# A change to a kernel

A Trainium2 kernel in raw Bass. Each change is traced through the code before it is run; then its result is given, and at the end why.

## The inputs

The reference program's inputs, by name, type and shape:

~~~text
x: float32 [8, 100, 256]
ctx_512: float32 [8, 361, 128]
L0_attn_Wk: float32 [256, 256]
L0_attn_bk: float32 [256]
L0_attn_Wv: float32 [256, 1024]
L0_attn_bv: float32 [1024]
L0_attn_Wf: float32 [1024, 256]
L0_attn_bf: float32 [256]
L0_xattn_Wq: float32 [256, 256]
L0_xattn_bq: float32 [256]
L0_xattn_Wk: float32 [128, 256]
L0_xattn_bk: float32 [256]
L0_xattn_Wv: float32 [128, 256]
L0_xattn_bv: float32 [256]
L0_ffn_W_shared: float32 [256, 256]
L0_ffn_b_shared: float32 [256]
L0_ffn_W_experts: float32 [8, 256, 256]
L0_ffn_b_experts: float32 [8, 256]
L0_ffn_W_router: float32 [8, 256]
L0_ffn_b_router: float32 [8]
L1_attn_w_qkv: float32 [768, 256]
L1_attn_w_proj: float32 [256, 256]
L1_attn_b_proj: float32 [256]
L1_xattn_Wq: float32 [256, 256]
L1_xattn_bq: float32 [256]
L1_xattn_Wk: float32 [128, 256]
L1_xattn_bk: float32 [256]
L1_xattn_Wv: float32 [128, 256]
L1_xattn_bv: float32 [256]
L1_xattn_Wo: float32 [256, 256]
L1_xattn_bo: float32 [256]
L1_ffn_centroids: float32 [8, 256]
L1_ffn_routing_bias: float32 [8]
L1_ffn_Wfc_r: float32 [8, 1024, 256]
L1_ffn_Wproj_r: float32 [8, 256, 1024]
L1_ffn_Wfc_sh: float32 [2, 1024, 256]
L1_ffn_Wproj_sh: float32 [2, 256, 1024]
L2_attn_w_qkv: float32 [256, 768]
L2_attn_b_qkv: float32 [768]
L2_attn_w_proj: float32 [256, 256]
L2_attn_b_proj: float32 [256]
L2_xattn_Wq: float32 [256, 1024]
L2_xattn_Wk: float32 [128, 1024]
L2_xattn_Wv: float32 [128, 1024]
L2_xattn_Wo: float32 [1024, 256]
L2_xattn_bo: float32 [256]
L2_ffn_w1_w: float32 [1024, 256]
L2_ffn_w1_s: float32 [1024]
L2_ffn_w2_w: float32 [1024, 256]
L2_ffn_w2_s: float32 [1024]
L2_ffn_h1_w: float32 [1024, 1024]
L2_ffn_h1_s: float32 [1024]
L2_ffn_h2_w: float32 [1024, 1024]
L2_ffn_h2_s: float32 [1024]
L2_ffn_w3_w: float32 [256, 1024]
L2_ffn_w3_s: float32 [256]
L3_attn_Wq: float32 [256, 256]
L3_attn_Wk: float32 [256, 64]
L3_attn_Wv: float32 [256, 64]
L3_attn_Wo: float32 [256, 256]
L3_xattn_Wq: float32 [256, 256]
L3_xattn_Wkv: float32 [512, 128]
L3_xattn_Wo: float32 [256, 256]
L3_ffn_gru_w_ih: float32 [3072, 256]
L3_ffn_gru_w_hh: float32 [3072, 1024]
L3_ffn_expr_w: float32 [1024, 256]
L3_ffn_ctx_w: float32 [1024, 256]
L3_ffn_ctx_b: float32 [1024]
L3_ffn_gate_w: float32 [8, 512, 256]
L3_ffn_up_w: float32 [8, 512, 256]
L3_ffn_down_w: float32 [8, 256, 512]
L3_ffn_shared_gate_w: float32 [512, 256]
L3_ffn_shared_up_w: float32 [512, 256]
L3_ffn_shared_down_w: float32 [256, 512]
~~~

## The kernel

This version passes the check below. Parts that the changes do not touch are left out, as marked.

~~~python
from contextlib import ExitStack, contextmanager
import numpy as np
import concourse.bass as bass
from concourse import mybir
F32 = mybir.dt.float32
I32 = mybir.dt.int32
ACT = mybir.ActivationFunctionType
ALU = mybir.AluOpType
AX = mybir.AxisListType.X
B, S, D, E = 8, 100, 256, 8
T = B * S
P = 128
C = D // P
NK, KR, KC = 361, 121, 3
NKP = KR * KC
CTX = 128
H = 16
HD = D // H
F1, E1 = 1024, 10
F2 = 1024
# ... lines 21 to 26 stand in the diff
def packing(*items):
# ... lines 28 to 34 left out
WA, WA_N = packing(
# ... lines 36 to 53 left out
AT_FW2 = 27900
AT_PJ3 = 31996
AT_FW = 34300
AT_WORK2 = 38396
AT_W12 = 39304
# ... lines 59 to 70 left out
class Count:
    def __init__(self, eng, sems):
        self.eng, self.sems = eng, sems
        self.before, self.now = dict(d_evac=2, a_evac=2), {}
        self.lap, self.per, self.parity = None, {}, {"d": 0, "a": 0}
    def add(self, key, n=1):
        self.now[key] = self.now.get(key, 0) + n
        return self.now[key]
# ... lines 79 to 86 left out
    def wait(self, key, n):
        self.eng.wait_ge(self.sems[key], self.value(key, n))
# ... lines 89 to 102 left out
        self.now, self.lap, self.per = {}, None, {}
def build(nc, dram, out):
    with ExitStack() as ctx:
        def sb(name, shape):
            return ctx.enter_context(nc.sbuf_tensor(name, shape, F32))
        def scratch(name, shape):
            return nc.dram_tensor(name, shape, F32, kind="Internal").ap()
        X = sb("X", [S, B * D])
        XN = sb("XN", [S, B * D])
        XNT = sb("XNT", [P, C, T])
        const = sb("const_sb", [P, CONST_N])
        arena = sb("arena", [P, ARENA])
# ... lines 115 to 118 left out
        small = sb("small", [S, 16, B, E])
# ... lines 120 to 123 left out
        peaks2 = sb("peaks2", [S, 3, 4, 2])
# ... lines 125 to 132 stand in the diff
            at, n = pack[name]
# ... lines 134 to 140 left out
        ident, ones, ones8 = cst("ident"), cst("ones"), cst("ones8")[0:1, :]
# ... lines 142 to 153 left out
        def block_of(at_, *dims):
            n_ = int(np.prod(dims))
# ... lines 156 to 169 stand in the diff
        pair_y = block_of(AT_PAIRS + 3328, 2, D)
# ... lines 171 to 187 left out
        g0 = 30720
        def gru(n):
            nonlocal g0
            a = arena[:, g0:g0 + n]
            g0 += n
# ... lines 193 to 204 stand in the diff
        xw_out = gru(2 * 3072).rearrange("p (i n) -> p i n", i=2)
        cb = gru(1024)
# ... lines 207 to 222 stand in the diff
            if start is not None:
# ... lines 224 to 293 left out
        assert 7168 <= at - B * NKP and at <= AT_WC, at
        names = (
# ... lines 296 to 309 stand in the diff
        RING = {"d": 4, "a": 6}
        MARK = {}
# ... lines 312 to 318 left out
        def before(table, ph, i, own=0):
# ... lines 320 to 328 left out
        def columns_of(b, n=1):
# ... lines 330 to 341 left out
        EXACT = ((0, 121), (121, 241), (241, 361))
# ... lines 343 to 353 left out
        def _(pe):
# ... lines 355 to 362 left out
            def full(ring, last):
                last.then_inc(sem[ring + "_full"], 1)
                n.add(ring + "_full")
# ... lines 366 to 371 left out
            def tokens(ring, parts, cols, bias=None):
                u, k = open_unit(ring)
                for i, (a, b) in enumerate(parts):
                    last = nc.tensor.matmul(u[0:S, 0:cols], a, b, start=i == 0, stop=bias is None and i == len(parts) - 1)
                if bias is not None:
                    last = nc.tensor.matmul(u[0:S, 0:cols], ones[0:1, 0:S], bias, start=False, stop=True)
                full(ring, last)
                return k
            passed = {}
            def wait(name, value):
                if passed.get(name, 0) < value:
                    pe.wait_ge(sem[name], value)
                    passed[name] = value
# ... lines 385 to 743 left out
            def stream(ph):
                for i in range(-3, items_of(ph) + 2):
# ... lines 746 to 748 left out
                    past, later = kind_of(ph, i - 1), kind_of(ph, i + 2)
# ... lines 750 to 812 left out
            def all_features(ring, parts, half):
                u, k = open_unit(ring)
                for i, (w, x) in enumerate(parts):
                    last = nc.tensor.matmul(u[:, 0:HALF], w, x[:, half * HALF:(half + 1) * HALF],
                                            start=i == 0, stop=i == len(parts) - 1)
                full(ring, last)
                return k
            def down(hid, w, chunks):
                for b in range(B):
                    tokens("d", [(hid[:, f, b * S:(b + 1) * S], w[:, f, :]) for f in range(chunks)], D)
            def router_rows(w):
                u, _ = open_unit("d")
                for b in range(B):
                    for kk in range(C):
                        last = nc.tensor.matmul(u[0:S, b * E:(b + 1) * E], XNT[:, kk, b * S:(b + 1) * S], w[:, kk, :],
# ... lines 828 to 836 left out
            def sort_pairs(stage):
# ... lines 838 to 840 left out
                for b in range(B - 1):
                    later = u[0:S, (b + 1) * E:B * E].rearrange("p (b e) -> p b e", e=E)
# ... lines 843 to 880 left out
            pe.wait_ge(sem["l_shared"], 16)
# ... lines 882 to 885 left out
            pe.wait_ge(sem["l_shared"], 32)
# ... lines 887 to 923 left out
            pe.wait_ge(sem["l_w3"], 32)
            down(h0T, w3, 8)
            pe.wait_ge(sem["l_wc"], 16)
            pe.wait_ge(sem["l_ctxs"], 48)
# ... lines 928 to 942 stand in the diff
            pe.wait_ge(sem["l_cw"], 32)
            pe.wait_ge(sem["zeroed"], 1)
# ... lines 945 to 950 left out
                                        start=False, stop=True, skip_group_check=True)
# ... lines 952 to 957 stand in the diff
                for ub in blocks:
                    for j in range(4):
                        last = nc.tensor.matmul(banks[32 * j:32 * j + 32, 2 * c + i, 0:384].rearrange("p (g n) -> p g n", g=3),
# ... lines 961 to 963 left out
            pe.wait_ge(sem["l_whh"], 16 * 32)
            with pe.Fori(0, S // 2) as t:
                for i in range(2):
                    pe.wait_ge(sem["h_turned"], 4 * t + 2 * i + 1)
                    gates(i, 0, (0, 1, 2, 3), opens=True)
                    gates(i, 1, (0, 1), opens=True)
                    pe.wait_ge(sem["h_turned"], 4 * t + 2 * i + 2)
# ... lines 971 to 984 stand in the diff
                    u, k = open_unit(ring)
# ... lines 986 to 1004 left out
            pe.wait_ge(sem["l_up%d" % shared_slot], load_of(1, shared_slot))
# ... lines 1006 to 1012 left out
            for t in range(PAIR_TILES + 1):
# ... lines 1014 to 1016 left out
                    ups.append(gated_up(t))
                if t >= 1:
                    gated_down(t - 1, ups[t - 1])
            pe.wait_ge(sem["l_held"], 16)
            down(h3, held_down, 4)
        @block.scalar
        def _(act):
            n = Count(act, sem)
            def take():
                n.next("a_full")
                bank = RING["a"] + n.parity["a"]
                n.parity["a"] ^= 1
                n.add("a_evac")
                return banks[:, bank, :]
            def evac(dst, rows, cols, func=ACT.Copy, scale=1.0):
                nc.scalar.activation(dst, like(dst, take()[0:rows, 0:cols]), func, scale=scale).then_inc(sem["a_evac"], 1)
# ... lines 1033 to 1036 left out
            def evacuate(dst, rows, cols, *key, func=ACT.Copy, bias=0.0, scale=1.0):
                u, evac_ = taken(*key)
                nc.scalar.activation(dst, u[0:rows, 0:cols], func, bias=bias, scale=scale).then_inc(sem[evac_], 1)
            def group_work(ph, i, r):
                qA = mem[ph].get("qA")
                for s, kind in enumerate(KINDS[ph]):
                    for g in range(2):
# ... lines 1044 to 1048 left out
                        if kind == "band" and (at_, r) == (0, 3):
                            u, evac_ = taken(ph, s, g, "v")
                            dst = vS[0:S, 4 * g:4 * g + 4, :].rearrange("p b (j e) -> p b j e", j=4)[:, :, :, 0:HD]
# ... lines 1052 to 1203 left out
            def turned_all():
                for b in range(B):
                    evac(XNT[:, :, b * S:(b + 1) * S], P, 2 * S)
# ... lines 1207 to 1227 left out
            for f in range(8):
                for half in range(2):
                    if 2 * f + half >= 2:
                        n.wait("d_evac", gated + 2 * f + half - 1)
                    u = take()
                    nc.scalar.activation(silu2[:, half, :], u[:, 0:HALF], ACT.Silu, scale=s2[:, 0, f:f + 1]
                                         ).then_inc(sem["a_evac"], 1)
            for i in range(16):
                dst = h1T if i < 8 else h0T
                for half in range(2):
                    u = take()
                    nc.scalar.activation(dst[:, i % 8, half * HALF:(half + 1) * HALF], u[:, 0:HALF], ACT.Gelu,
                                         scale=s2[:, 2 + i // 8, i % 8:i % 8 + 1]).then_inc(sem["a_evac"], 1)
# ... lines 1241 to 1253 stand in the diff
                    for c in range(2):
                        k = 2 * i + c + 1
                        us = slice(c * P, (c + 1) * P)
                        act.wait_ge(sem["pre"], 4 * t + k)
                        nc.scalar.activation(rz[:, c, :], pre[:, c, :], ACT.Sigmoid).then_inc(sem["rz_done"], 1)
# ... lines 1259 to 1270 stand in the diff
            gated = n.got("d_evac")
            def gated_features(i):
                u = take()
                if i >= 2:
                    n.wait("d_evac", gated + i - 1 + (1 if i >= 4 else 0))
                nc.scalar.activation(silu3[:, i % 2, :], u[:, 0:HALF], ACT.Silu).then_inc(sem["a_evac"], 1)
            for i in range(2):
                gated_features(i)
            n.wait("gate_d", n.add("gate_d"))
            nc.scalar.activation(small[:, 12, :, 0], small[:, 11, :, 0], ACT.Exp).then_inc(sem["gate_e"], 1)
# ... lines 1281 to 1286 left out
        def _(dve):
            n = Count(dve, sem)
            steps = [0]
            def step(ins):
                steps[0] += 1
                ins.then_inc(sem["v_step"], 1)
                dve.wait_ge(sem["v_step"], steps[0])
            def settle():
                step(nc.vector.memset(idle[:, 0:1], 0.0))
            signals = [1]
            def signal(key, by=1):
                signals[0] += 1
                nc.vector.memset(idle[:, signals[0]:signals[0] + 1], 0.0).then_inc(sem[key], by)
# ... lines 1300 to 1308 left out
            def take():
                n.next("d_full")
                bank = RING["d"] + n.parity["d"]
                n.parity["d"] ^= 1
                n.add("d_evac")
                return banks[:, bank, :]
            def emptied(last):
                last.then_inc(sem["d_evac"], 1)
# ... lines 1317 to 1320 left out
            def evac(dst, rows, cols):
                emptied(nc.vector.tensor_copy(dst, like(dst, take()[0:rows, 0:cols])))
# ... lines 1323 to 1583 left out
            nc.vector.memset(stats[:, :, :], 0.0).then_inc(sem["d_evac"], 2)
            nc.vector.memset(small[:, :, :, :], 0.0).then_inc(sem["a_evac"], 2)
            nc.vector.memset(banks[:, 6:8, 4 * S:416], 0.0).then_inc(sem["psum_set"], 1)
            settle()
            dve.wait_ge(sem["l_x"], 16)
# ... lines 1589 to 1609 left out
            def phase_over():
                signal("phase")
# ... lines 1612 to 1644 left out
            def shared_rows(then=None):
                for b in range(B):
                    xs = X[:, b * D:(b + 1) * D]
                    emptied(nc.vector.tensor_tensor(xs, xs, take()[0:S, 0:D], ALU.add))
                    if then is not None:
                        own()
                        then(b)
                own()
            def pair_tiles(stage):
                def turned(t):
                    dve.wait_ge(sem["xt_full"], stage * PAIR_TILES + t + 1)
                    nc.vector.tensor_copy(pair_xT[:, t % 2].rearrange("p k t -> p (k t)"), banks[:, t % 2, 0:D]).then_inc(sem["xt_evac"], 1)
                turned(0)
                for t in range(PAIR_TILES + 1):
# ... lines 1659 to 1664 left out
                    if t >= 1:
                        k = t - 1
                        u = take()
                        if k >= 2:
# ... lines 1669 to 1675 stand in the diff
                        for b in range(2 * g, 2 * g + 2):
# ... lines 1677 to 1682 stand in the diff
            sort_tables()
            dve.wait_ge(sem["l_rb"], 32)
            u = take()
# ... lines 1686 to 1688 left out
            n.wait("d_evac", n.got("d_evac"))
# ... lines 1690 to 1712 left out
            dve.wait_ge(sem["l_w3"], 32)
# ... lines 1714 to 1721 left out
            phase_over()
            norm_all()
            step(nc.vector.memset(mean[:, :, :], 0.0))
            n.wait("a_evac", n.got("a_evac"))
            for kk in range(C):
# ... lines 1727 to 1737 stand in the diff
                    own()
                    step(nc.vector.memset(xin[:, :, :, :], 0.0))
# ... lines 1740 to 1796 stand in the diff
            step(nc.vector.tensor_scalar(t(2), dots[:, 0], 1e-12, None, ALU.max))
            step(nc.vector.reciprocal(t(3), t(2)))
            step(nc.vector.tensor_tensor(t(4), dots[:, 0], t(3), ALU.mult))
# ... lines 1800 to 1802 left out
            step(nc.vector.reciprocal(t(5), t(4)))
# ... lines 1804 to 1829 stand in the diff
                n.next("a_evac")
                emptied(nc.vector.tensor_tensor(h3[:, i // 2, i % 2 * HALF:i % 2 * HALF + HALF], take()[:, 0:HALF], silu3[:, i % 2, :], ALU.mult))
# ... lines 1832 to 1834 left out
            shares(B)
# ... lines 1836 to 1843 stand in the diff
            def step(ins):
                steps[0] += 1
                ins.then_inc(sem["g_step"], 1)
                pool.wait_ge(sem["g_step"], steps[0])
# ... lines 1848 to 1929 left out
        def _(sp):
            def load(dst, name, s, n=16):
                sp.dma_start(dst, dram[name]).then_inc(sem[s], n)
# ... lines 1933 to 1937 left out
            def row_of(name):
                at_, n_ = WA[name]
# ... lines 1940 to 1960 left out
            for b in range(B):
                _, _, evac_, value = unit_of(("A", "pv", 3 * B + b))
                sp.wait_ge(sem[evac_], value)
                sp.dma_start(turned_rows[b], XNT[:, :, columns_of(b)]).then_inc(sem["o_turn"], 16)
# ... lines 1965 to 1969 left out
            fcs = dram["fc"].rearrange("(e p) n -> e p n", e=E1)
# ... lines 1971 to 1979 stand in the diff
            sp.dma_start(arena[:, 0:WB_USED], dram["WB"][:, 0:WB_USED]).then_inc(sem["l_wb"], 16)
# ... lines 1981 to 1984 left out
            sp.dma_start(mem["B"]["ctx"], ctx_rows).then_inc(sem["l_ctxs"], 16)
            sp.wait_ge(sem["l_wb"], 48)
            sp.dma_start(arena[16:17, WB["wo"][0]:WB["wo"][0] + D], bias_of("r_bo")).then_inc(sem["l_wb"], 16)
            def expert_of(t):
                return sp.value_load(tiles_i[0:1, t:t + 1], min_val=0, max_val=E - 1)
            def load_up(stage, t):
                if t == 1 and stage == 0:
                    sp.wait_ge(sem["a_full"], MARK["shared1_up"])
                if t == shared_slot and stage == 1:
                    sp.wait_ge(sem["d_full"], MARK["shared3_up"])
# ... lines 1995 to 2001 stand in the diff
                    sp.wait_ge(sem["d_full"], MARK["shared1_down"])
# ... lines 2003 to 2009 stand in the diff
                    sp.wait_ge(sem["xt_full"], stage * PAIR_TILES + t - 2)
# ... lines 2011 to 2031 left out
            gus = dram["gu"].rearrange("(e p) n -> e p n", e=E3)
            dns = dram["dn"].rearrange("(e p) n -> e p n", e=E3)
# ... lines 2034 to 2043 left out
                sp.dma_start(mem["C"]["ctx"], ctx_rows).then_inc(sem["l_ctxs"], 16)
# ... lines 2045 to 2056 left out
            for i in range(16):
                if i >= 4:
                    sp.wait_ge(sem["a_evac"], MARK["slots"][i - 4])
# ... lines 2060 to 2062 left out
            sp.wait_ge(sem["phase"], 4)
            load(arena[:, 24576:30720], "wih", "l_gru")
# ... lines 2065 to 2113 stand in the diff
                sp.dma_start(out[4 * g:4 * g + 4].rearrange("b s d -> s b d"), X[:, 4 * g * D:4 * g * D + 4 * D].rearrange("s (b d) -> s b d", b=4)
# ... lines 2115 to 2151 left out
def layouts(a):
# ... lines 2153 to 2195 left out
    return dict(
        const=pack(CONST, CONST_N, constants()), x=a["x"], ctxT=context.reshape(B * CTX, NKP),
        WA=pack(WA, WA_N, wa), WB=pack(WB, WB_N, wb), WC=pack(WC, WC_N, wc),
# ... lines 2199 to 2205 left out
        ew=rows_first(t("expr_w").T), gu=np.concatenate(gate_up, 0),
        dn=stack(list(t("down_w")) + [t("shared_down_w")]))
def kernel(**inputs):
# ... lines 2209 to 2212 left out
    dram = {name: nc.dram_tensor(name, m.shape, F32, kind="ExternalInput").ap() for name, m in arrays.items()}
# ... lines 2214 to 2216 left out
~~~

## The check

Each version is built for the chip and then run in the instruction-level simulator with its race detector on. The run must end, and the outputs must be finite and agree with the reference within bounds. A version can fail by a data race, a semaphore race, a deadlock, NaN or inf, wrong values, a read of memory that it has not written, or a refusal by the build. The simulator fills memory that was never written with NaN and refuses most reads of bytes that still belong to an earlier tile.

## Change 1, to the kernel above

~~~diff
--- before.py
+++ after.py
@@ -21,6 +21,10 @@
 F3, E3 = 512, 9
 G, ED = 1024, 128
 HALF = T // 2
+LAP = 10
+LAPS = S // LAP
+ROWS = LAP * B
+STEPS_IN_TILE = P // B
 TILES = -(-T // P)
 EPS = 1e-5
 MASKED = -1e30
@@ -125,8 +129,10 @@
         rbias = sb("rbias", [S, E])
         banks = ctx.enter_context(nc.psum_tensor("banks", [P, 8, 512], F32))
         turned = scratch("turned", (B, D * S))
-        history = scratch("history", (B, S, G))
-        xw = scratch("xw", (T, 3 * G))
+        history = scratch("history", (S, B, G))
+        xw = scratch("xw", ((S + 2) * B, 3 * G))
+        shown = scratch("shown", (T, G))
+        score_rows = scratch("score_rows", (T, E))
         pair_rows = scratch("pair_rows", (PAIR_TILES * P, D))
         pair_outs = scratch("pair_outs", (PAIR_TILES * P, D))
         def cut(pack, base, name, *dims):
@@ -156,14 +162,15 @@
             names_ = "abc"[:len(dims)]
             a = arena[:, at_:at_ + n_]
             return a if len(dims) == 1 else a.rearrange("p (%s) -> p %s" % (" ".join(names_), " ".join(names_)), **dict(zip(names_[:-1], dims)))
-        up_at = (AT_W12, AT_FW, AT_FW2)
-        down_at = (AT_W12 + 2048, AT_FW + 2048, AT_PJ3)
-        up_w = [block_of(a_, 2, 1024) for a_ in up_at]
-        gate_up_w = [block_of(a_, 2, 2, 512) for a_ in up_at]
-        held_down = block_of(AT_PJ3 + 1024, 4, D)
+        up_at = ((AT_W12, AT_FW, AT_FW2), (0, 3072, 6144))
+        down_at = ((AT_W12 + 2048, AT_FW + 2048, AT_PJ3), (2048, 5120, 8192))
+        held_at = 9216
+        up_w = [block_of(a_, 2, 1024) for a_ in up_at[0]]
+        gate_up_w = [block_of(a_, 2, 2, 512) for a_ in up_at[1]]
+        held_down = block_of(held_at, 4, D)
         shared_slot = PAIR_TILES % 3
-        small_down_w = [block_of(a_, 4, D) for a_ in down_at]
-        down_w = [block_of(a_, 8, D) for a_ in down_at]
+        down_w = [block_of(a_, 8, D) for a_ in down_at[0]]
+        small_down_w = [block_of(a_, 4, D) for a_ in down_at[1]]
         pair_x = block_of(AT_PAIRS, 3, D)
         pair_xT = block_of(AT_PAIRS + 768, 2, C, P)
         pair_h = block_of(AT_PAIRS + 1280, 2, 8, P)
@@ -193,12 +200,15 @@
             return a
         h = gru(512).rearrange("p (i n) -> p i n", i=2)
         hT = gru(512).rearrange("p (i n) -> p i n", i=2)
+        pre_at = g0
         pre = gru(512).rearrange("p (c n) -> p c n", c=2)
         rz = gru(512).rearrange("p (c n) -> p c n", c=2)
         omz = gru(256)
         zh = gru(256)
         cand = gru(256)
         t1 = gru(256)
+        pre_on = arena[:, pre_at:g0]
+        assert g0 - pre_at == 2048
         mean = gru(64).rearrange("p (k q) -> p k q", k=2)
         warm = gru(8)
         xin = gru(2 * 768).rearrange("p (i g n) -> p i g n", i=2, g=3)
@@ -207,16 +217,17 @@
         assert g0 <= ARENA, g0
         cw = xw_out[:, 1, 0:2048].rearrange("p (k g) -> p k g", k=2)
         wih_flat = arena[:, 24576:30720].rearrange("p (k n) -> p k n", k=2)
-        ew = arena[:, 0:2048].rearrange("p (k g) -> p k g", k=2)
-        R = arena[0:S, 2048:2048 + 2 * G].rearrange("p (i g) -> p i g", i=2)
-        ex = arena[0:S, 4096:4096 + G]
-        prod = arena[0:S, 5120:5120 + G]
-        dots = arena[0:S, 6144:6144 + 3 * B * E].rearrange("p (q b e) -> p q b e", q=3, b=B)
-        gram = arena[0:S, 6400:6400 + 512].rearrange("p (b q) -> p b q", b=B)
-        gsq = arena[0:S, 6912:6912 + 512].rearrange("p (b q) -> p b q", b=B)
-        pen = arena[0:S, 7424:7424 + 16]
-        h3 = arena[:, 8192:8192 + 3200].rearrange("p (f t) -> p f t", f=4)
-        silu3 = arena[:, 12288:12288 + 800].rearrange("p (r t) -> p r t", r=2)
+        ew = pre_on.rearrange("p (k g) -> p k g", k=2)
+        seen = arena[0:ROWS, 24576:25600]
+        expr = arena[0:ROWS, 25600:26624]
+        prod = arena[0:ROWS, 26624:28672].rearrange("p (i g) -> p i g", i=2)
+        gram = arena[0:ROWS, 28672:29312].rearrange("p (c q) -> p c q", c=LAPS)
+        gsq = arena[0:ROWS, 29312:29952].rearrange("p (c q) -> p c q", c=LAPS)
+        dots = arena[0:ROWS, 29952:30192].rearrange("p (q c e) -> p q c e", q=3, c=LAPS)
+        pen = arena[0:S, 30192:30208]
+        tabs = arena[0:ROWS, 14300:15260].rearrange("p (i c e) -> p i c e", i=12, c=LAPS)
+        h3 = arena[:, 10240:13440].rearrange("p (f t) -> p f t", f=4)
+        silu3 = arena[:, 13440:14240].rearrange("p (r t) -> p r t", r=2)
         at = 0
         def room(n, start=None):
             nonlocal at
@@ -296,14 +307,14 @@
             "d_full", "d_evac", "a_full", "a_evac",
             "xn", "root_in", "root_out", "gate_d", "gate_e", "turn0", "turn1", "v_step", "a_step", "silu", "phase", "raw",
             "gates0", "gates1", "pre", "rz_done", "n_in", "n_done", "h_new", "h_turned", "xw0", "xw1", "l_x0", "l_x1", "l_whh",
-            "pen_in", "R_used", "zeroed",
+            "pen_in", "seen_used", "expr_used", "scored", "zeroed",
             "m_full0", "m_full1", "m_evac0", "m_evac1", "sc_full", "sc_free", "t_full", "t_masked", "t_free", "t_free_d", "ln", "known", "rotated", "set_open", "set_done", "y_set", "psum_set", "g_step", "peaks", "scaled", "divided", "gelu", "gates_ready", "doubled",
             "l_ctxs", "l_wo", "l_wa0", "l_small",
             "picked", "placed", "tiles_known", "zero_set", "xt_full", "xt_evac", "y_ready",
             "l_zero", "l_sorted", "l_held", "l_up0", "l_up1", "l_up2", "l_down0", "l_down1", "l_down2", "l_shared",
             "l_px0", "l_px1", "l_px2", "l_py0", "l_py1", "l_back0", "l_back1", "l_back2", "l_back3",
             "l_const", "l_x", "l_wa", "l_wb", "l_wc", "l_rb", "l_w2", "l_s0", "l_s1",
-            "l_s2", "l_s3", "l_w3", "l_gru", "l_cw", "l_h0", "l_h1", "l_gu", "l_dn", "l_ew", "l_R0", "l_R1",
+            "l_s2", "l_s3", "l_w3", "l_gru", "l_cw", "l_h0", "l_h1", "l_gu", "l_dn", "l_ew", "l_seen", "l_expr", "l_pad", "l_score",
             "o_turn", "l_out")
         sem = {name: ctx.enter_context(nc.semaphore(name)) for name in names}
         block = ctx.enter_context(nc.Block())
@@ -928,15 +939,19 @@
             pe.wait_ge(sem["l_wo"], 16 * 24)
             stream("C")
             turn_all()
-            def input_gates(i):
+            def by_step(kk, i):
+                steps_ = slice(STEPS_IN_TILE * i, min(STEPS_IN_TILE * (i + 1), S))
+                return XNT[:, kk, :].rearrange("p (b s) -> p s b", b=B)[:, steps_, :]
+            def token_products(i, w, units):
                 rows = min(P, T - i * P)
-                for q in range(6):
+                for q in range(units):
                     ring = "ad"[q % 2]
                     u, k = open_unit(ring)
                     for kk in range(C):
-                        last = nc.tensor.matmul(u[0:rows, :], XNT[:, kk, i * P:i * P + rows], wih_flat[:, kk, 512 * q:512 * q + 512],
-                                                start=kk == 0, stop=kk == C - 1)
+                        last = nc.tensor.matmul(u[0:rows, :], by_step(kk, i), w[:, kk, 512 * q:512 * q + 512], start=kk == 0, stop=kk == C - 1)
                     full(ring, last)
+            def input_gates(i):
+                token_products(i, wih_flat, 6)
             MARK["xw"] = {key: n.value(key, n.got(key)) for key in ("d_evac", "a_evac")}
             pe.wait_ge(sem["l_gru"], 16)
             input_gates(0)
@@ -952,6 +967,9 @@
             full("d", last)
             for i in range(1, TILES):
                 input_gates(i)
+            pe.wait_ge(sem["l_ew"], 16)
+            for i in range(TILES):
+                token_products(i, ew, 2)
             evacuated("a")
             evacuated("d")
             def gates(i, c, blocks, opens=False):
@@ -971,14 +989,9 @@
                     gates(i, 0, (4, 5, 6, 7)).then_inc(sem["gates0"], 1)
                     gates(i, 1, (2, 3))
                     gates(i, 1, (4, 5, 6, 7)).then_inc(sem["gates1"], 1)
-            pe.wait_ge(sem["l_ew"], 16)
-            pe.wait_ge(sem["h_turned"], 2 * S + 2)
-            for b in range(B):
-                for j in range(2):
-                    tokens("a", [(XNT[:, kk, b * S:(b + 1) * S], ew[:, kk, 512 * j:512 * j + 512]) for kk in range(C)], 512)
             pe.wait_ge(sem["pen_in"], 1)
             u, k = open_unit("d")
-            full("d", nc.tensor.matmul(u[0:S, 0:1], ones[0:S, 0:S], pen[:, 8:9], start=True, stop=True))
+            full("d", nc.tensor.matmul(u[0:ROWS, 0:1], ones[0:ROWS, 0:ROWS], pen[0:ROWS, 8:9], start=True, stop=True))
             def gated_up(t):
                 pairs_ready(1, t)
                 for u_, ring in enumerate("ad"):
@@ -1241,13 +1254,13 @@
             n.add("d_evac", 16 + 8)
             stream("C")
             turned_all()
-            for i in range(TILES):
-                rows = min(P, T - i * P)
-                for q in (0, 2, 4):
-                    if i >= 2 and q == 0:
-                        act.wait_ge(sem["xw%d" % (i % 2)], 16 * (i // 2))
+            for i in range(2 * TILES):
+                rows = min(P, T - i % TILES * P)
+                if i >= 2:
+                    act.wait_ge(sem["xw%d" % (i % 2)], 16 * (i // 2))
+                for q in (0, 2, 4) if i < TILES else (0,):
                     evac(xw_out[0:rows, i % 2, 512 * q:512 * q + 512], rows, 512)
-            n.add("d_evac", 1 + 3 * TILES)
+            n.add("d_evac", 1 + 4 * TILES)
             nc.scalar.preload_act_table(ACT.Sigmoid)
             with act.Fori(0, S // 2) as t:
                 for i in range(2):
@@ -1259,12 +1272,7 @@
                         nc.scalar.activation(omz[:, us], pre[:, c, P:2 * P], ACT.Sigmoid, scale=-1.0)
                         act.wait_ge(sem["n_in"], 4 * t + k)
                         nc.scalar.activation(cand[:, us], t1[:, us], ACT.Tanh).then_inc(sem["n_done"], 1)
-            for b in range(B):
-                if b:
-                    act.wait_ge(sem["R_used"], b)
-                for j in range(2):
-                    evac(ex[:, 512 * j:512 * j + 512], S, 512)
-            for i, norms in enumerate((dots[:, 0:2], small[:, 7])):
+            for i, norms in enumerate((dots[:, 0:2], tabs[:, 7])):
                 act.wait_ge(sem["root_in"], i + 1)
                 nc.scalar.activation(norms, norms, ACT.Sqrt).then_inc(sem["root_out"], 1)
             n.add("d_evac")
@@ -1669,7 +1677,7 @@
                             dve.wait_ge(sem["l_py%d" % (k % 2)], rows_of(stage, k - 2, 2))
                         emptied(nc.vector.tensor_copy(pair_y[:, k % 2], u[:, 0:D]))
                         signal("y_ready")
-            def pairs_back(stage):
+            def pairs_back(stage, then=lambda g: None):
                 for g in range(4):
                     dve.wait_ge(sem["l_back%d" % g], 64 * stage + 64)
                     for k in range(2):
@@ -1677,6 +1685,7 @@
                             xs = X[:, b * D:(b + 1) * D]
                             last = nc.vector.scalar_tensor_tensor(xs, pair_back[:, b, k, :], small[:, 5 + 2 * k, b, 0:1], xs, ALU.mult, ALU.add)
                         step(last)
+                    then(g)
             phase_over()
             norm_all()
             step(nc.vector.tensor_tensor(X[:, :], X[:, :], XN[:, :], ALU.add))
@@ -1727,11 +1736,11 @@
                 last = nc.vector.tensor_reduce(mean[:, kk, 0:B], XNT[:, kk, :].rearrange("p (b s) -> p b s", b=B), AX, ALU.add)
             step(last)
             nc.vector.tensor_scalar(mean[:, :, :], mean[:, :, :], 1.0 / S, None, ALU.mult).then_inc(sem["zeroed"], 1)
-            for i in range(TILES):
-                rows = min(P, T - i * P)
-                for q in (1, 3, 5):
-                    if i >= 2 and q == 1:
-                        dve.wait_ge(sem["xw%d" % (i % 2)], 16 * (i // 2))
+            for i in range(2 * TILES):
+                rows = min(P, T - i % TILES * P)
+                if i >= 2:
+                    dve.wait_ge(sem["xw%d" % (i % 2)], 16 * (i // 2))
+                for q in (1, 3, 5) if i < TILES else (1,):
                     evac(xw_out[0:rows, i % 2, 512 * q:512 * q + 512], rows, 512)
                 if i == 0:
                     emptied(nc.vector.tensor_copy(h[:, 1, :], take()[:, 0:256]))
@@ -1740,57 +1749,84 @@
                     signal("h_new", 2)
                     for j in range(2):
                         signal("l_h%d" % j, 64)
-            n.add("a_evac", 3 * TILES)
+            n.add("a_evac", 4 * TILES)
             for c in range(2):
                 nc.vector.transpose(hT[:, 1, c * P:(c + 1) * P], h[:, 1, c * P:(c + 1) * P]).then_inc(sem["h_turned"], 1)
             dve.sem_clear(sem["v_step"])
             steps[0] = 0
-            with dve.Fori(0, S // 2) as t:
-                for i in range(2):
-                    for c in range(2):
-                        k = 2 * i + c + 1
-                        us = slice(c * P, (c + 1) * P)
-                        hn = banks[:, 2 * c + i, 2 * P:3 * P]
-                        dve.wait_ge(sem["gates%d" % c], 2 * t + i + 1)
-                        if c == 0:
-                            dve.wait_ge(sem["l_x%d" % i], 64 * t + 64)
-                        nc.vector.tensor_tensor(pre[:, c, :].rearrange("p (g n) -> p g n", g=2),
-                                                banks[:, 2 * c + i, 0:2 * P].rearrange("p (g n) -> p g n", g=2),
-                                                xin[:, i, 0:2, us], ALU.add).then_inc(sem["pre"], 1)
-                        dve.wait_ge(sem["rz_done"], 4 * t + k)
-                        step(nc.vector.tensor_tensor(t1[:, us], rz[:, c, 0:P], hn, ALU.mult))
-                        nc.vector.tensor_tensor(t1[:, us], t1[:, us], xin[:, i, 2, us], ALU.add).then_inc(sem["n_in"], 1)
-                        step(nc.vector.tensor_tensor(zh[:, us], rz[:, c, P:2 * P], h[:, 1 - i, us], ALU.mult))
-                        dve.wait_ge(sem["n_done"], 4 * t + k)
-                        step(nc.vector.tensor_tensor(cand[:, us], cand[:, us], omz[:, us], ALU.mult))
-                        if c == 0:
-                            dve.wait_ge(sem["l_h%d" % i], 64 * t + 64)
-                        nc.vector.tensor_tensor(h[:, i, us], cand[:, us], zh[:, us], ALU.add).then_inc(sem["h_new"], 1)
-                        dve.wait_ge(sem["h_new"], 4 * t + k + 2)
-                        nc.vector.transpose(hT[:, i, us], h[:, i, us]).then_inc(sem["h_turned"], 1)
+            def step_of(i, at_):
+                for c in range(2):
+                    k = 2 * i + c + 1
+                    us = slice(c * P, (c + 1) * P)
+                    hn = banks[:, 2 * c + i, 2 * P:3 * P]
+                    dve.wait_ge(sem["gates%d" % c], at_(2, i + 1))
+                    if c == 0:
+                        dve.wait_ge(sem["l_x%d" % i], at_(64, 64))
+                    nc.vector.tensor_tensor(pre[:, c, :].rearrange("p (g n) -> p g n", g=2),
+                                            banks[:, 2 * c + i, 0:2 * P].rearrange("p (g n) -> p g n", g=2),
+                                            xin[:, i, 0:2, us], ALU.add).then_inc(sem["pre"], 1)
+                    dve.wait_ge(sem["rz_done"], at_(4, k))
+                    step(nc.vector.tensor_tensor(t1[:, us], rz[:, c, 0:P], hn, ALU.mult))
+                    nc.vector.tensor_tensor(t1[:, us], t1[:, us], xin[:, i, 2, us], ALU.add).then_inc(sem["n_in"], 1)
+                    step(nc.vector.tensor_tensor(zh[:, us], rz[:, c, P:2 * P], h[:, 1 - i, us], ALU.mult))
+                    dve.wait_ge(sem["n_done"], at_(4, k))
+                    step(nc.vector.tensor_tensor(cand[:, us], cand[:, us], omz[:, us], ALU.mult))
+                    if c == 0:
+                        dve.wait_ge(sem["l_h%d" % i], at_(64, 64))
+                    nc.vector.tensor_tensor(h[:, i, us], cand[:, us], zh[:, us], ALU.add).then_inc(sem["h_new"], 1)
+                    dve.wait_ge(sem["h_new"], at_(4, k + 2))
+                    nc.vector.transpose(hT[:, i, us], h[:, i, us]).then_inc(sem["h_turned"], 1)
+            def settled():
                 settle()
                 dve.sem_clear(sem["v_step"])
                 steps[0] = 0
             eight = lambda a: a.rearrange("p (e d) -> p e d", d=ED)
-            dve.wait_ge(sem["h_turned"], 2 * S + 2)
+            def dots_of(k, chunk):
+                into = prod[:, k % 2, :]
+                if k < 3:
+                    x, y = ((expr, expr), (expr, seen), (seen, seen))[k]
+                    last = nc.vector.tensor_tensor(into, x, y, ALU.mult)
+                    if k == 1:
+                        last.then_inc(sem["expr_used"], 1)
+                        settle()
+                    else:
+                        step(last)
+                    dst = dots[:, (1, 2, 0)[k], chunk, :]
+                    m = E
+                else:
+                    s_ = k - 2
+                    m = E - s_
+                    step(nc.vector.tensor_tensor(into[:, 0:m * ED], seen[:, 0:m * ED], seen[:, s_ * ED:], ALU.mult))
+                    dst = gram[:, chunk, s_:s_ + (m - 1) * (E + 1) + 1:E + 1]
+                last = nc.vector.tensor_reduce(dst, into[:, 0:m * ED].rearrange("p (o e d) -> p o e d", o=1, d=ED), AX, ALU.add)
+                if k == 9:
+                    last.then_inc(sem["seen_used"], 1)
+            signal("seen_used")
+            with dve.Fori(0, LAP // 2) as t:
+                for i in range(2):
+                    step_of(i, lambda a, b_: a * t + b_)
+                settled()
+            with dve.Fori(1, LAPS) as lap:
+                for k in range(LAP):
+                    step_of(k % 2, lambda a, b_: (a * LAP // 2) * lap + (a * (k // 2) + b_))
+                    if k == 0:
+                        dve.wait_ge(sem["l_expr"], 16 * lap)
+                    if k == 1:
+                        dve.wait_ge(sem["l_seen"], 16 * lap)
+                    dots_of(k, bass.ds(lap - 1, 1))
+                settled()
+            dve.wait_ge(sem["l_expr"], 16 * LAPS)
+            dve.wait_ge(sem["l_seen"], 16 * LAPS)
+            for k in range(LAP):
+                dots_of(k, slice(LAPS - 1, LAPS))
             sort_tables()
-            for b in range(B):
-                dve.wait_ge(sem["l_R%d" % (b % 2)], 16 * (b // 2 + 1))
-                rb = R[:, b % 2, :]
-                step(nc.vector.tensor_tensor(prod, rb, rb, ALU.mult))
-                step(nc.vector.tensor_reduce(dots[:, 0, b, :], eight(prod), AX, ALU.add))
-                for s_ in range(1, E):
-                    m = E - s_
-                    step(nc.vector.tensor_tensor(prod[:, 0:m * ED], rb[:, 0:m * ED], rb[:, s_ * ED:], ALU.mult))
-                    step(nc.vector.tensor_reduce(gram[:, b, s_:s_ + (m - 1) * (E + 1) + 1:E + 1], eight(prod[:, 0:m * ED]), AX, ALU.add))
-                    step(nc.vector.tensor_copy(gram[:, b, E * s_:E * s_ + (m - 1) * (E + 1) + 1:E + 1], gram[:, b, s_:s_ + (m - 1) * (E + 1) + 1:E + 1]))
-                n.wait("a_evac", n.add("a_evac", 2))
-                step(nc.vector.tensor_tensor(prod, ex, ex, ALU.mult))
-                step(nc.vector.tensor_reduce(dots[:, 1, b, :], eight(prod), AX, ALU.add))
-                nc.vector.tensor_tensor(prod, ex, rb, ALU.mult).then_inc(sem["R_used"], 1)
-                dve.wait_ge(sem["R_used"], b + 1)
-                step(nc.vector.tensor_reduce(dots[:, 2, b, :], eight(prod), AX, ALU.add))
-            t = lambda i: small[:, i]
+            dve.wait_ge(sem["seen_used"], LAPS + 1)
+            for s_ in range(1, E):
+                m = E - s_
+                last = nc.vector.tensor_copy(gram[:, :, E * s_:E * s_ + (m - 1) * (E + 1) + 1:E + 1],
+                                             gram[:, :, s_:s_ + (m - 1) * (E + 1) + 1:E + 1])
+            step(last)
+            t = lambda i: tabs[:, i]
             step(nc.vector.tensor_copy(gram[:, :, 0:E * E:E + 1], dots[:, 0]))
             signal("root_in")
             dve.wait_ge(sem["root_out"], 1)
@@ -1804,26 +1840,26 @@
             step(nc.vector.tensor_tensor(t(6), dots[:, 2], t(3), ALU.mult))
             step(nc.vector.tensor_tensor(t(6), t(6), t(5), ALU.mult))
             step(nc.vector.tensor_scalar(t(6), t(6), -1.0, 1.0, ALU.mult, ALU.add))
-            for b in range(B):
-                gb = gram[:, b, :].rearrange("p (e f) -> p e f", e=E)
-                step(nc.vector.tensor_tensor(gb, gb, t(3)[:, b, :].unsqueeze(2).to_broadcast([S, E, E]), ALU.mult))
-                step(nc.vector.tensor_tensor(gb, gb, t(3)[:, b, :].unsqueeze(1).to_broadcast([S, E, E]), ALU.mult))
+            g4 = gram.rearrange("p c (e f) -> p c e f", e=E)
+            step(nc.vector.tensor_tensor(g4, g4, t(3).unsqueeze(3).to_broadcast([ROWS, LAPS, E, E]), ALU.mult))
+            step(nc.vector.tensor_tensor(g4, g4, t(3).unsqueeze(2).to_broadcast([ROWS, LAPS, E, E]), ALU.mult))
             step(nc.vector.tensor_scalar(gram[:, :, 0:E * E:E + 1], gram[:, :, 0:E * E:E + 1], -1.0, None, ALU.add))
             step(nc.vector.tensor_tensor(gsq, gram, gram, ALU.mult))
-            g3 = gsq.rearrange("p b (e f) -> p (b e) f", e=E)
-            t7 = t(7).rearrange("p b e -> p (b e)")
+            g3 = gsq.rearrange("p c (e f) -> p (c e) f", e=E)
+            t7 = t(7).rearrange("p c e -> p (c e)")
             nc.vector.tensor_reduce(t7, g3, AX, ALU.add).then_inc(sem["root_in"], 1)
             dve.wait_ge(sem["root_out"], 2)
             step(nc.vector.tensor_scalar(t(7), t(7), 1e-12, None, ALU.max))
             step(nc.vector.reciprocal(t(7), t(7)))
-            gr = gram.rearrange("p b (e f) -> p (b e) f", e=E)
-            step(nc.vector.tensor_tensor(gr, gr, t7.unsqueeze(2).to_broadcast([S, B * E, E]), ALU.mult))
+            gr = gram.rearrange("p c (e f) -> p (c e) f", e=E)
+            step(nc.vector.tensor_tensor(gr, gr, t7.unsqueeze(2).to_broadcast([ROWS, LAPS * E, E]), ALU.mult))
             step(nc.vector.tensor_tensor(gsq, gram, gram, ALU.mult))
-            nc.vector.tensor_reduce(pen[:, 8:9], gsq.rearrange("p b q -> p (b q)"), AX, ALU.add).then_inc(sem["pen_in"], 1)
-            emptied(nc.vector.tensor_scalar(pen[:, 9:10], take()[0:S, 0:1], 1.0 / T, 1.0, ALU.mult, ALU.add))
+            nc.vector.tensor_reduce(pen[0:ROWS, 8:9], gsq.rearrange("p c q -> p (c q)"), AX, ALU.add).then_inc(sem["pen_in"], 1)
+            emptied(nc.vector.tensor_scalar(pen[0:ROWS, 9:10], take()[0:ROWS, 0:1], 1.0 / T, 1.0, ALU.mult, ALU.add))
             own()
-            step(nc.vector.tensor_scalar(t(0), t(6), pen[:, 9:10], None, ALU.mult))
-            step(nc.vector.tensor_copy(t(1), t(0)))
+            nc.vector.tensor_scalar(t(0), t(6), pen[0:ROWS, 9:10], None, ALU.mult).then_inc(sem["scored"], 1)
+            dve.wait_ge(sem["l_score"], 32)
+            step(nc.vector.tensor_copy(small[:, 1], small[:, 0]))
             pick_two(B, small[:, 0], small[:, 1])
             pairs_chosen()
             def gated_features(i):
@@ -1836,8 +1872,8 @@
             for i in range(2, 8):
                 gated_features(i)
             pair_tiles(1)
-            pairs_back(1)
-            shared_rows(lambda b: phase_over() if b % 4 == 3 else None)
+            shared_rows()
+            pairs_back(1, lambda g: phase_over() if g % 2 else None)
         @block.gpsimd
         def _(pool):
             steps = [0]
@@ -1971,9 +2007,9 @@
             pjs = dram["pj"].rearrange("(e p) n -> e p n", e=E1)
             words = lambda at_, n_: arena[:, at_:at_ + n_]
             sp.wait_ge(sem["phase"], 1)
-            sp.dma_start(words(up_at[1], 2048), fcs[E]).then_inc(sem["l_shared"], 16)
+            sp.dma_start(words(up_at[0][1], 2048), fcs[E]).then_inc(sem["l_shared"], 16)
             sp.wait_ge(sem["l_shared"], 16)
-            sp.dma_start(words(down_at[1], 2048), pjs[E]).then_inc(sem["l_shared"], 16)
+            sp.dma_start(words(down_at[0][1], 2048), pjs[E]).then_inc(sem["l_shared"], 16)
             sp.wait_ge(sem["zero_set"], 1)
             sp.dma_start(pair_rows.rearrange("(t p) d -> p t d", p=P), pair_y[:, 0].unsqueeze(1).to_broadcast([P, PAIR_TILES, D])
                          ).then_inc(sem["l_zero"], 16)
@@ -1995,7 +2031,7 @@
                 if t >= 3:
                     sp.wait_ge(sem["da"[stage == 0] + "_full"], MARK["up%d" % stage][t - 3])
                 experts = (fcs, gus)[stage]
-                sp.dma_start(words(up_at[t % 3], 2048), experts[bass.ds(expert_of(t), 1)].rearrange("o p n -> (o p) n")
+                sp.dma_start(words(up_at[stage][t % 3], 2048), experts[bass.ds(expert_of(t), 1)].rearrange("o p n -> (o p) n")
                              if t < PAIR_TILES else experts[E + 1]).then_inc(sem["l_up%d" % (t % 3)], 16)
             def load_down(stage, t):
                 if t == 1 and stage == 0:
@@ -2003,7 +2039,7 @@
                 if t >= 3:
                     sp.wait_ge(sem["d_full"], MARK["down%d" % stage][t - 3])
                 experts, n_ = ((pjs, 2048), (dns, 1024))[stage]
-                sp.dma_start(words(down_at[t % 3], n_), experts[bass.ds(expert_of(t), 1)].rearrange("o p n -> (o p) n")
+                sp.dma_start(words(down_at[stage][t % 3], n_), experts[bass.ds(expert_of(t), 1)].rearrange("o p n -> (o p) n")
                              if t < PAIR_TILES else experts[E + 1]).then_inc(sem["l_down%d" % (t % 3)], 16)
             def load_rows(stage, t):
                 if t >= 3:
@@ -2065,49 +2101,74 @@
             load(xw_out[:, 1, 0:2048], "ctx_w", "l_cw")
             load(cb[0:1, :], "ctx_b", "l_cw")
             whh_rows = dram["whh"].rearrange("(v q) (j c n) -> v q j c n", v=4, c=2, n=3072)
-            for j in range(4):
-                for c in range(2):
-                    for v in range(4):
-                        ub = 4 * c + v
-                        sp.dma_start(arena[32 * j:32 * j + 32, 3072 * ub:3072 * ub + 3072], whh_rows[v, :, j, c, :]
-                                     ).then_inc(sem["l_whh"], 16)
-            for i in range(TILES):
-                rows = min(P, T - i * P)
-                sp.wait_ge(sem["a_evac"], MARK["xw"]["a_evac"] + 3 * i + 3)
-                sp.wait_ge(sem["d_evac"], MARK["xw"]["d_evac"] + 3 * i + 3 + (i > 0))
-                sp.dma_start(xw[i * P:i * P + rows, :], xw_out[0:rows, i % 2, :]).then_inc(sem["xw%d" % (i % 2)], 16)
-            sp.wait_ge(sem["xw0"], 16 * 4)
-            sp.wait_ge(sem["xw1"], 16 * 3)
-            by_group = history.rearrange("b s (j u) -> s j b u", j=4)
-            x_rows = xw.rearrange("(b s) (j g u) -> s j b g u", b=B, j=4, g=3)
+            parts = [(j, c, v) for j in range(4) for c in range(2) for v in range(4)]
+            def load_whh(some):
+                for j, c, v in some:
+                    ub = 4 * c + v
+                    sp.dma_start(arena[32 * j:32 * j + 32, 3072 * ub:3072 * ub + 3072], whh_rows[v, :, j, c, :]).then_inc(sem["l_whh"], 16)
+            by_group = history.rearrange("s b (j u) -> s j b u", j=4)
+            x_rows = xw.rearrange("(s b) (j g u) -> s j b g u", b=B, j=4, g=3)
+            def load_x(row, i):
+                for j in range(4):
+                    src_ = x_rows[bass.ds(row, 1), j].rearrange("o b g u -> (o b) g u")
+                    sp.dma_start(xin[32 * j:32 * j + B, i], src_).then_inc(sem["l_x%d" % i], 16)
+            def store_h(row, i):
+                for j in range(4):
+                    sp.dma_start(by_group[bass.ds(row, 1), j].rearrange("o b u -> (o b) u"), h[32 * j:32 * j + B, i, :]
+                                 ).then_inc(sem["l_h%d" % i], 16)
+            seen_rows = history.rearrange("(c s) b g -> c (s b) g", s=LAP)
+            expr_rows = shown.rearrange("(c p) g -> c p g", p=ROWS)
+            load_whh(parts[0:8])
+            for i in range(2 * TILES):
+                rows = min(P, T - i % TILES * P)
+                later = i - TILES + 1
+                sp.wait_ge(sem["a_evac"], MARK["xw"]["a_evac"] + (3 * i + 3 if later <= 0 else 3 * TILES + later))
+                sp.wait_ge(sem["d_evac"], MARK["xw"]["d_evac"] + (3 * i + 3 if later <= 0 else 3 * TILES + later) + (i > 0))
+                if later <= 0:
+                    sp.dma_start(xw[i * P:i * P + rows, :], xw_out[0:rows, i % 2, :]).then_inc(sem["xw%d" % (i % 2)], 16)
+                    load_whh(parts[8 + 4 * i:12 + 4 * i])
+                else:
+                    at_ = (i - TILES) * P
+                    sp.dma_start(shown[at_:at_ + rows, :], xw_out[0:rows, i % 2, 0:G]).then_inc(sem["xw%d" % (i % 2)], 16)
+                if i == 0:
+                    sp.dma_start(xw[T:T + 2 * B, :], xw_out[0:2 * B, 0, :]).then_inc(sem["l_pad"], 16)
+                    sp.wait_ge(sem["l_pad"], 16)
+                    load(pre_on, "ew", "l_ew")
+                if i == 3:
+                    for k in range(2):
+                        load_x(k, k)
+            sp.wait_ge(sem["xw0"], 16 * TILES)
+            sp.wait_ge(sem["xw1"], 16 * TILES)
+            sp.dma_start(expr, expr_rows[0]).then_inc(sem["l_expr"], 16)
+            def transfers_of(row, i, at_):
+                sp.wait_ge(sem["n_in"], at_(4, 2 * i + 2))
+                load_x(row + 2, i)
+                sp.wait_ge(sem["h_new"], at_(4, 2 * i + 4))
+                store_h(row, i)
+            with sp.Fori(0, LAP // 2) as t:
+                for i in range(2):
+                    transfers_of(2 * t + i, i, lambda a, b_: a * t + b_)
+            with sp.Fori(1, LAPS) as lap:
+                for i in range(2):
+                    sp.wait_ge(sem["l_h%d" % i], 64 * LAP // 2 * lap + 64)
+                sp.wait_ge(sem["seen_used"], lap)
+                sp.dma_start(seen, seen_rows[bass.ds(lap - 1, 1)].rearrange("o p g -> (o p) g")).then_inc(sem["l_seen"], 16)
+                for k in range(LAP):
+                    transfers_of(LAP * lap + k, k % 2, lambda a, b_: (a * LAP // 2) * lap + (a * (k // 2) + b_))
+                    if k == LAP // 2:
+                        sp.wait_ge(sem["expr_used"], lap)
+                        sp.dma_start(expr, expr_rows[bass.ds(lap, 1)].rearrange("o p g -> (o p) g")).then_inc(sem["l_expr"], 16)
             for i in range(2):
-                for j in range(4):
-                    sp.dma_start(xin[32 * j:32 * j + B, i], x_rows[i, j]).then_inc(sem["l_x%d" % i], 16)
-            with sp.Fori(0, S // 2 - 1) as t:
-                for i in range(2):
-                    sp.wait_ge(sem["n_in"], 4 * t + 2 * i + 2)
-                    for j in range(4):
-                        sp.dma_start(xin[32 * j:32 * j + B, i], x_rows[bass.ds(2 * t + 2 + i, 1), j].rearrange("o b g u -> (o b) g u")
-                                     ).then_inc(sem["l_x%d" % i], 16)
-                    sp.wait_ge(sem["h_new"], 4 * t + 2 * i + 4)
-                    for j in range(4):
-                        sp.dma_start(by_group[bass.ds(2 * t + i, 1), j].rearrange("o b u -> (o b) u"), h[32 * j:32 * j + B, i, :]
-                                     ).then_inc(sem["l_h%d" % i], 16)
-            for i in range(2):
-                sp.wait_ge(sem["h_new"], 2 * S - 2 + 2 * i + 2)
-                for j in range(4):
-                    sp.dma_start(by_group[S - 2 + i, j], h[32 * j:32 * j + B, i, :]).then_inc(sem["l_h%d" % i], 16)
+                sp.wait_ge(sem["l_h%d" % i], 64 * (S // 2 + 1))
+            sp.wait_ge(sem["seen_used"], LAPS)
+            sp.dma_start(seen, seen_rows[LAPS - 1]).then_inc(sem["l_seen"], 16)
             sp.wait_ge(sem["h_turned"], 2 * S + 2)
-            load(arena[:, 0:2048], "ew", "l_ew")
-            sp.wait_ge(sem["l_h0"], 64 * (S // 2 + 1))
-            sp.wait_ge(sem["l_h1"], 64 * (S // 2 + 1))
-            for b in range(B):
-                if b >= 2:
-                    sp.wait_ge(sem["R_used"], b - 1)
-                sp.dma_start(R[:, b % 2, :], history[b]).then_inc(sem["l_R%d" % (b % 2)], 16)
-                if b == 1:
-                    sp.dma_start(words(up_at[shared_slot], 2048), gus[E]).then_inc(sem["l_up%d" % shared_slot], 16)
-                    sp.dma_start(words(AT_PJ3 + 1024, 1024), dns[E]).then_inc(sem["l_held"], 16)
+            sp.dma_start(words(up_at[1][shared_slot], 2048), gus[E]).then_inc(sem["l_up%d" % shared_slot], 16)
+            sp.dma_start(words(held_at, 1024), dns[E]).then_inc(sem["l_held"], 16)
+            sp.wait_ge(sem["scored"], 1)
+            sp.dma_start(score_rows.rearrange("(c p) e -> p c e", p=ROWS), tabs[:, 0]).then_inc(sem["l_score"], 16)
+            sp.wait_ge(sem["l_score"], 16)
+            sp.dma_start(small[:, 0], score_rows.rearrange("(s b) e -> s b e", b=B)).then_inc(sem["l_score"], 16)
             tile_transfers(1, PAIR_TILES - 1)
             for g in range(2):
                 sp.wait_ge(sem["phase"], 5 + g)
~~~

### Trace

1. The hunks in order.
 - Constants: LAP=10, LAPS=10, ROWS=80, STEPS_IN_TILE=16.
 - DRAM: `history` becomes (S,B,G), `xw` grows to 102*8 rows, and `shown` and `score_rows` are new.
 - Expert weight slots get one address set per stage.
 - `pre_on` spans `pre`..`t1`. `ew`, `seen`, `expr`, `prod`, `gram`, `gsq`, `dots`, `pen`, `tabs`, `h3` and `silu3` are re-placed in the arena.
 - Semaphores: `seen_used`, `expr_used`, `scored`, `l_seen`, `l_expr`, `l_pad`, `l_score`.
 - PE: token rows are taken step-major, and the `ew` products move ahead of the recurrence.
 - ACT and DVE: the evacuation loop runs 2*TILES trips through `xw_out`.
 - DVE: laps of the recurrence with dot products inside, then batched tables, and a reordered tail.
 - SP: `load_whh` is spread out, a pad store is added, laps are run, and scores go through DRAM.

2. Shapes. TILES = 7, and the last tile has 800-768 = 32 rows. `by_step(kk, 6)` covers steps 96..99, which is 4*8 = 32 columns; tile 0 covers steps 0..15, which is 128. Row order is (s b), matching `x_rows = xw.rearrange("(s b) (j g u) -> s j b g u"...)`. Each output is 512 fp32, one bank, the limit the Trainium skill gives for a matmul. Shapes hold.

3. `pre_on`: 512+512+4*256 = 2048, as asserted, and `ew` as (2,1024) fits. Could the recurrence write `pre` while PE reads `ew`? DVE writes `pre` after `gates0`. PE increments that after the `ew` products, and the Trainium skill's TensorE page says matmuls complete in program order. Closed.

4. Arena overlays. `expr` and `seen` at 24576..26624 lie on `wih`. SP loads `expr` after `xw0` and `xw1` reach 112, and those stores follow evacuation of every tile, so `wih` has been read. `prod` ends at 28672, `gram` at 29312, `gsq` at 29952, `dots` at 30192 and `pen` at 30208, below 30720. `tabs` at 14300..15260 is under `whh` (0..24576), but DVE writes it only after the last step, whose gates have finished. `silu3` ends at 14240, short of `tabs`. Nothing overlaps live.

5. Lap semaphores. `seen_used` gets 1 from the signal and one per lap. SP in lap 1 needs 1; in lap 9 it needs 9 (1+8 laps); the final wait for 10 is met by 1+9. DVE's last wait is for 11, after the tail's k=9. `l_seen`: lap L needs 16L, and the tail needs 160. `expr_used` in lap L is raised at k=1, and SP waits for it at k=5 of the same lap. `l_h` at lap 1: 320+64 is five stores plus the initial 64. SP issues the row stores after `h_new`, and DVE at lap k=1 waits for `l_seen`, issued before SP's k=0 transfers. In lap 1 the loads for rows 10 and 11 were issued at rows 8 and 9, so DVE can get there. No cycle appears.

6. First writes of `gram`: the diagonal comes from `dots[:, 0]`, the upper entries from k=3..9 (s_=1..7), and the lower ones from the copy. `dots` gets all three planes at k=0..2. `small[:, 0]` is refilled by DMA after `l_score` 16, and DVE waits for 32. Each has a writer.

7. The reads of xw past the end: `load_x(row + 2, i)` reaches rows 100 and 101, DRAM rows 800..815. They are written by `sp.dma_start(xw[T:T + 2 * B, :], xw_out[0:2 * B, 0, :])`. Its `l_pad` wait is on SP, before `load_x`, so the DRAM side is ordered.

8. The other side of that pad store: it reads `xw_out[0:16, 0, 0:3072]`. Who next writes slot 0? The evacuation with i=2, on ACT (q=0,2,4) and DVE (q=1,3,5). Does that wait cover the pad store? The line is `act.wait_ge(sem["xw%d" % (i % 2)], 16 * (i // 2))`, for i=2 `xw0 >= 16`. DVE's is the same. SP's order at i=0 is the store to `xw[0:128]` with `xw0` +16, then `load_whh(parts[8:12])`, and only then the pad store with `l_pad` +16. So `xw0` reaches 16 on the first store alone, possibly before the pad store is issued.

9. Could another edge order them? `l_pad` is waited on only by SP: `sp.wait_ge(sem["l_pad"], 16)`, and it is a new name, so unprinted unchanged lines hold no wait on it. What follows it on SP is `load(pre_on, "ew", "l_ew")`. PE waits for `l_ew` after `for i in range(1, TILES): input_gates(i)`, so after the products of tiles 1..6 are issued. Tile 2's products depend on ring evacuations, `wih`, `XNT` and PE's earlier waits, none of which is on `l_pad`. ACT at i=1 has no `xw` wait, and `xw1` is first needed at i=3. SP's i=1 store does come after `l_pad`, but it signals `xw1`, which i=2 does not look at.

10. Could the queue itself order it? An earlier DMA's completion says nothing of a later DMA, and the Trainium skill's DMA page says only the full completion increment of a DMA shows that its data has moved. Here the later DMA is the reader and its increment is `l_pad`. So the slot-0 writes of i=2, rows 0:128 and all six column blocks, overlap rows 0:16 that the pad store reads, with no edge either way.

11. Later trips: i=4 needs `xw0 >= 32`, which follows the i=2 store. SP issues that after `l_pad`, so those are ordered. Only i=2 is open. For i=7..13 the store of slot i%2 is counted: i=13 needs `xw1 >= 96`, six stores (1,3,5,7,9,11). The ring totals, 3*7+7 = 28 per engine, match `n.add("a_evac", 4 * TILES)` and DVE's extra 1 for `h`.

12. Weighing. Lap counts, overlays and first writes hold in the printed lines. The unordered pair is the pad store's read of `xw_out` slot 0 against the ACT and DVE writes at i=2. It exists on every schedule as a missing edge, and comes before the recurrence. The pad values are never consumed by a step, so outputs need not be wrong; a race report is the expected first failure.

Verdict before the run: it fails with a data race (chance of passing: 10 in 100).

### Result

The version was refused by the build.

~~~text
AssertionError: matmul: the stationary operand (lhsT) lowers to [[1600, 128], [1, 16], [100, 8]], which must be a [K, M] pattern with exactly one free dimension (got 3 dims including the partition dim); slice or rearrange lhsT so its free dims merge (the compiler back end: "RHS AP can only have one free dimension")
  line 364, in build: @block.tensor
  line 957, in _: input_gates(0)
  line 954, in input_gates: token_products(i, wih_flat, 6)
  line 951, in token_products: last = nc.tensor.matmul(u[0:rows, :], by_step(kk, i), w[:, kk, 512 * q:512 * q + 512], start=kk == 0, stop=kk == C - 1)
~~~

## Trying a fix

The message says that `lhsT` lowers to `[[1600, 128], [1, 16], [100, 8]]`: 128 partitions, 16 steps with step 1, then 8 batches with step 100 (`S`). Those two free dims cannot merge, and a stationary operand may have one. The new `by_step` brings this about by asking for columns in (s b) order from `XNT`, which `turned_all` fills in (b s) order. A repair can supply a step-major `XNT` at the last turn. The writer on ACT is the place that needs no further 1600 words; a product tile is then one plain slice. The mean's view must follow, and so must the stationary columns taken from `h3`, whose order likely comes from `XNT` through left-out lines. The unordered pad store of steps 8 to 10 is mended too: it must complete before the store that raises `xw0`.

~~~diff
--- before.py
+++ after.py
@@ -940,7 +940,4 @@
             stream("C")
             turn_all()
-            def by_step(kk, i):
-                steps_ = slice(STEPS_IN_TILE * i, min(STEPS_IN_TILE * (i + 1), S))
-                return XNT[:, kk, :].rearrange("p (b s) -> p s b", b=B)[:, steps_, :]
             def token_products(i, w, units):
                 rows = min(P, T - i * P)
@@ -949,5 +946,5 @@
                     u, k = open_unit(ring)
                     for kk in range(C):
-                        last = nc.tensor.matmul(u[0:rows, :], by_step(kk, i), w[:, kk, 512 * q:512 * q + 512], start=kk == 0, stop=kk == C - 1)
+                        last = nc.tensor.matmul(u[0:rows, :], XNT[:, kk, i * P:i * P + rows], w[:, kk, 512 * q:512 * q + 512], start=kk == 0, stop=kk == C - 1)
                     full(ring, last)
             def input_gates(i):
@@ -1032,5 +1029,6 @@
                     gated_down(t - 1, ups[t - 1])
             pe.wait_ge(sem["l_held"], 16)
-            down(h3, held_down, 4)
+            for b in range(B):
+                tokens("d", [(h3[:, f, b:T:B], held_down[:, f, :]) for f in range(4)], D)
         @block.scalar
         def _(act):
@@ -1254,5 +1252,6 @@
             n.add("d_evac", 16 + 8)
             stream("C")
-            turned_all()
+            for b in range(B):
+                evac(XNT[:, :, b:T:B], P, 2 * S)
             for i in range(2 * TILES):
                 rows = min(P, T - i % TILES * P)
@@ -1734,5 +1733,5 @@
             n.wait("a_evac", n.got("a_evac"))
             for kk in range(C):
-                last = nc.vector.tensor_reduce(mean[:, kk, 0:B], XNT[:, kk, :].rearrange("p (b s) -> p b s", b=B), AX, ALU.add)
+                last = nc.vector.tensor_reduce(mean[:, kk, 0:B], XNT[:, kk, :].rearrange("p (s b) -> p b s", b=B), AX, ALU.add)
             step(last)
             nc.vector.tensor_scalar(mean[:, :, :], mean[:, :, :], 1.0 / S, None, ALU.mult).then_inc(sem["zeroed"], 1)
@@ -2125,4 +2124,7 @@
                 sp.wait_ge(sem["a_evac"], MARK["xw"]["a_evac"] + (3 * i + 3 if later <= 0 else 3 * TILES + later))
                 sp.wait_ge(sem["d_evac"], MARK["xw"]["d_evac"] + (3 * i + 3 if later <= 0 else 3 * TILES + later) + (i > 0))
+                if i == 0:
+                    sp.dma_start(xw[T:T + 2 * B, :], xw_out[0:2 * B, 0, :]).then_inc(sem["l_pad"], 16)
+                    sp.wait_ge(sem["l_pad"], 16)
                 if later <= 0:
                     sp.dma_start(xw[i * P:i * P + rows, :], xw_out[0:rows, i % 2, :]).then_inc(sem["xw%d" % (i % 2)], 16)
@@ -2132,6 +2134,4 @@
                     sp.dma_start(shown[at_:at_ + rows, :], xw_out[0:rows, i % 2, 0:G]).then_inc(sem["xw%d" % (i % 2)], 16)
                 if i == 0:
-                    sp.dma_start(xw[T:T + 2 * B, :], xw_out[0:2 * B, 0, :]).then_inc(sem["l_pad"], 16)
-                    sp.wait_ge(sem["l_pad"], 16)
                     load(pre_on, "ew", "l_ew")
                 if i == 3:
~~~

Each product tile now reads one contiguous column run, so the pattern has one free dim; `h3` gives a single dim of 100 columns with step 8. The ring counts stay as they were, and no buffer is added. The pad store completes before `xw0` rises. The main risks are a left-out reader of `XNT` that still expects (b s) order, the left-out `like` on a stepped output, and a further fault in the laps that the build refusal hid. Chance of passing: 60 in 100.

The patched version failed with a semaphore race.

~~~text
SemaphoreRace: The program ends on core 0 but no engine of the core is ordered after these semaphore increments. Wait for each on core 0 before the program ends (a plain Pool drain also waits for Pool's own DMAs):
  semaphore $126 l_x0: SP (I-17586) (incremented it to 3216), SP (I-17591) (incremented it to 3232), SP (I-17596) (incremented it to 3248), SP (I-17601) (incremented it to 3264)
  semaphore $127 l_x1: SP (I-17632) (incremented it to 3216), SP (I-17637) (incremented it to 3232), SP (I-17642) (incremented it to 3248), SP (I-17647) (incremented it to 3264)
~~~

### A second try, on top of the first

The run shows that the stationary-operand refusal is gone; another fault that it hid now shows. The message says that the program ends with nothing ordered after the last four increments of `l_x0` and of `l_x1`, which raise each from 3200 to 3264. Change 1 set this off with `load_x(row + 2, i)` on every row: steps 98 and 99 load the pad rows 100 and 101. Each `load_x` is four DMAs of 16, that is 64; 51 loads per parity make 3264. DVE's last wait, in lap 9 at `k // 2` of 4, is 320 * 9 + 64 * 4 + 64 = 3200, so the pad rows are never waited for. A repair can supply a wait for 3264 on each. SP's loop after the laps already waits there for the `l_h` totals, so the wait belongs beside them and keeps the laps uniform.

~~~diff
--- before.py
+++ after.py
@@ -2161,4 +2161,5 @@
             for i in range(2):
                 sp.wait_ge(sem["l_h%d" % i], 64 * (S // 2 + 1))
+                sp.wait_ge(sem["l_x%d" % i], 64 * (S // 2 + 1))
             sp.wait_ge(sem["seen_used"], LAPS)
             sp.dma_start(seen, seen_rows[LAPS - 1]).then_inc(sem["l_seen"], 16)
~~~

64 * (100 // 2 + 1) is 3264, exactly the last value that the message gives for both semaphores, so SP is ordered after every load of `xin`. The loads were issued earlier by SP itself and wait for nothing further, so no deadlock follows. The message names no other semaphore. What remains open is the comparison of values, if it comes after this check, where a left-out reader of `XNT` in (b s) order would show. Chance of passing: 80 in 100.

The patched version passed the check.

The run confirms that the build takes the operand, every DMA's increment is ordered and the outputs agree; it is the check's run, not a chip's. The patch cures both faults and keeps the laps. The pad store now completes before the first `xw` store is issued; waits for `l_pad` on ACT and DVE before their trip i=2 would have closed that gap too. That hunk was not tested alone. The first try rested on left-out lines for the order of `h3` and for `like`. The pad rows are still loaded although no step uses them; not loading rows past 99 would also have closed the second fault.

## Why change 1 failed

The rule that decides the first case comes from the message: a stationary operand may have only one free dimension. Two free dims merge only if the outer step equals the inner step times the inner count, here 100·8 = 800; it is 1. Before the change the operand was `XNT[:, kk, i * P:i * P + rows]`, one run of step 1.

The second rule comes from the last failing run: some engine must be ordered after each DMA's semaphore increment before the program ends, also when nothing uses the data. Before the change the loop `sp.Fori(0, S // 2 - 1)` loaded no row past 99, and DVE waited for that row's load. The change also loads rows 100 and 101, which have no reader to wait for them.

On a chip. The build refuses this version, so no program exists and nothing reaches a chip.

The trace in hindsight. Step 2 went wrong. It counted "steps 0..15" times 8 batches as "128" columns, noted that row order matches `x_rows`, and ended "Shapes hold." Those counts hold, but the strides were never written out. It was assumed that any access pattern with the right element count may be stationary.

Steps 8 to 10 describe an ordering gap that no run tested: the build refused the failing version, and the first try mended the pad store along with the operand. Step 12 was wrong to expect a race report as the first failure.

Step 5 checked no wait for the loads of the pad rows, and step 7 followed those loads only on the DRAM side. Step 12 noted that "The pad values are never consumed by a step", but not that their increments then have no waiter. The patched version adds that wait on SP.

To carry over. When a change gives a matmul a rearranged stationary operand, write out its [step, count] pairs and check that the free dims merge into one; a correct element count does not show it. When it adds transfers, find the wait that covers their last increments, also where nothing reads the data.
